# A change to a kernel

A Trainium2 kernel in raw Bass. Each change is traced through the code before it is run; then its result is given, and at the end why.

## The inputs

From the reference program:

~~~python
kernel_name = 'mk_conv_preact_d4_conv_nchw384_r2_eb9fee'
~~~

The reference program's inputs, by name, type and shape:

~~~text
x: float32 [2, 192, 64, 64]
L0_conv_w_qkv: float32 [576, 192]
L0_conv_w_dw3: float32 [576, 1, 3, 3]
L0_conv_w_dw5: float32 [576, 1, 5, 5]
L0_conv_w_dw7: float32 [576, 1, 7, 7]
L0_conv_w_pconv: float32 [576, 1728]
L0_conv_w_proj: float32 [192, 192]
L0_conv_temperature: float32 [8, 1, 1]
L0_conv_attn_scales: float32 [3]
L1_conv_w_qkv: float32 [576, 192]
L2_conv_W_proj: float32 [416, 192]
L2_conv_b_proj: float32 [416]
L2_conv_A_log: float32 [192, 16]
L2_conv_D: float32 [192]
L2_conv_dt_bias: float32 [192]
L2_conv_W_out: float32 [192, 192]
L2_conv_b_out: float32 [192]
L3_conv_w: float32 [192, 1, 7, 7]
L3_conv_b: float32 [192]
~~~

## The kernel

This version passes the check below. Parts that the changes do not touch are left out, as marked.

~~~python
import concourse.bass as bass
from concourse import mybir
from contextlib import ExitStack
F32 = mybir.dt.float32
BF16 = mybir.dt.bfloat16
F16 = mybir.dt.float16
ALU = mybir.AluOpType
ACT = mybir.ActivationFunctionType
AX = mybir.AxisListType.X
B, C, H, W = 2, 192, 64, 64
HW = H * W
HC = C // 2
QKV = 3 * C
# ... lines 14 to 20 left out
BLOCKS = 128
TAPROWS = 56
YS = 3
MD = 3 * PHASES
PLANE = 18 * 8
PITCH = 4 * PLANE
PITCH0 = 4 * BLOCKS
TAPS0 = 2 * MD
SHIFTED = [0, 1, 2, 5, 6, 7]
BP = 8
UPB = BP // 2
NBATCH = QKV // (2 * BP)
NK = 14
# ... lines 34 to 69 left out
def linear(nc, out, wa, wc, o0, t, src, n0, n):
    last = None
    if t < 2:
        lo = 64 * t
        nc.tensor.matmul(out, wa[:, o0:o0 + 128], src[:, t, n0:n0 + n], start=True, stop=False)
        return nc.tensor.matmul(out, wc[lo:lo + 64, o0:o0 + 128], src[lo:lo + 64, 2, n0:n0 + n], start=False, stop=True)
    for b in range(B):
        lo = 64 * b
        nc.tensor.matmul(out[lo:lo + 64], wa[:, o0 + 128:o0 + 192], src[:, b, n0:n0 + n], start=True, stop=False)
    for b in range(B):
        lo = 64 * b
        last = nc.tensor.matmul(out[lo:lo + 64], wc[lo:lo + 64, o0 + 128:o0 + 192], src[lo:lo + 64, 2, n0:n0 + n],
                                start=False, stop=True)
    return last
def build(nc, inp, out):
    with ExitStack() as ctx:
        SIZE = 53100
        mem = ctx.enter_context(nc.sbuf_tensor("mem", [128, SIZE], F32))
        ps = ctx.enter_context(nc.psum_tensor("ps", [128, 8, 512], F32))
        n_sem = [0]
        def sem(name):
            n_sem[0] += 1
            return ctx.enter_context(nc.semaphore(f"{name}_{n_sem[0]}"))
        sem.norm_steps = [0]
        sem.product = [sem(n) for n in ("product_weights_high_part", "product_weights_low_part", "product_x_high_part",
                                        "product_x_low_part", "product_in_psum", "product_added")]
        sem.product_uses = [0, 0]
        sem.attention = [sem(n) for n in ("attn_consts", "attn_chain", "attn_square_sums", "attn_roots", "attn_k_diagonal",
                                          "attn_k_broadcast", "attn_centred", "attn_exp")]
        sem.attention_steps = [0]
        sem.norm = ([sem("norm_x_loaded") for _ in range(NT)], sem("norm_consts"), sem("norm_moments"),
                    sem("norm_vector_chain"), sem("norm_averaged"), sem("norm_rooted"), sem("norm_var_ready"),
# ... lines 102 to 108 stand in the diff
        x2 = dram("x_after_1", [B, C, HW])
        xin = inp["x"].rearrange("b c h w -> b c (h w)")
        xout = out.rearrange("b c h w -> b c (h w)")
        ar = Arena(mem, SIZE)
        ident = ar.take(128)
# ... lines 114 to 121 left out
        layer0_depthwise(nc, sem, fresh(), ps, inp, xin, ident, base_d, d_dram, gacc)
        vpx = mem[:, SIZE - NT * HW:SIZE].bitcast(F16).rearrange("p (a f t c) -> p a f t c", a=2, f=PHASES, t=NT)
        early = Arena(mem, SIZE - NT * HW)
        early.at = early.size - 1400
        vt = mem[:, early.at - NT * HW:early.at].bitcast(F16).rearrange("p (a t n) -> p a t n", a=2, t=NT)
        early = (early.take(HH), early.take(2), early.take(3), early.take(HD, HD), early.take(HD), early.take(2, C),
                 early.take16(128, dt=F16))
        layer0_pointwise(nc, sem, fresh(), ps, inp, d_dram, gacc, vpx, early, ident)
        ar = fresh()
        xt = ar.take(NT, HW)
        keep = ar.at
        layer0_attention(nc, sem, fresh(), ps, inp, vpx, vt, early, ident, gacc, attn_w, xin, xt, stats)
        x2_stored = layer1(nc, sem, fresh(), ps, inp, xt, x2, ident, gacc, attn_w, stats)
        layer2(nc, sem, fresh(), ps, inp, xt, x2, x2_stored, ident, stats)
        layer3(nc, sem, fresh(), ps, inp, xt, xout, planes_d, conv_d, stats)
def group_norm(nc, sem, ar, ps, inp, layer, ident, xt, x_dram=None, dst=None, apply=True,
               more_sp=None, more_pool=None, ready_stats=None):
# ... lines 139 to 146 left out
    rs = ar.take(NT)
    t1 = ar.take(NT)
    nb = ar.take(NT)
    (loaded, consts, stat_done, chain, averaged, rooted, ready, normed) = sem.norm
    before = sem.norm_steps[0]
    steps = (NT * 8 if ready_stats is None else 0) + NT + 1 + 4 + 7
    sem.norm_steps[0] = before + steps
    stats = stats if ready_stats is None else ready_stats
    dst = xt if dst is None else dst
    L = layer
    if x_dram is not None:
        rest_loaded = [sem("norm_x_rest_loaded") for _ in range(2)]
    with nc.Block() as block:
        @block.sync
# ... lines 161 to 170 stand in the diff
            if more_sp is not None:
                more_sp(sp)
        if more_pool is not None:
            @block.gpsimd
            def _(pool):
                more_pool(pool)
        @block.vector
        def _(dve):
            n = [before]
            def step(ins):
                ins.then_inc(chain, 1)
                n[0] += 1
                dve.wait_ge(chain, n[0])
            for t in range(NT):
                if x_dram is not None and t < 2:
# ... lines 186 to 192 stand in the diff
            if n[0]:
                dve.wait_ge(chain, n[0])
            for t in range(NT):
                ins = nc.vector.bn_aggr(mv[:, t, :], stats[:, t * 8:t * 8 + 8, :].rearrange("p a b -> p (a b)"))
# ... lines 197 to 208 left out
            step(nc.vector.reciprocal(rs, sd))
            step(nc.vector.tensor_tensor(sd, rs, rs, ALU.mult))
            step(nc.vector.tensor_tensor(sd, sd, var, ALU.mult))
            step(nc.vector.tensor_scalar(sd, sd, -0.5, 1.5, ALU.mult, ALU.add))
            step(nc.vector.tensor_tensor(rs, rs, sd, ALU.mult))
            step(nc.vector.tensor_tensor(nb, gst[:, :, 0], rs, ALU.mult))
            step(nc.vector.tensor_scalar(nb, nb, -1.0, None, ALU.mult))
            if apply:
                nc.vector.tensor_scalar(dst[:, 0], xt[:, 0], rs[:, 0:1], nb[:, 0:1], ALU.mult, ALU.add).then_inc(normed[0], 1)
                nc.vector.tensor_scalar(dst[:, 1], xt[:, 1], rs[:, 1:2], nb[:, 1:2], ALU.mult, ALU.add).then_inc(normed[1], 1)
        @block.tensor
        def _(pe):
            pe.wait_ge(consts, 16 * (L + 2))
            pe.wait_ge(stat_done, L + 1)
            for t in range(NT):
                last = linear(nc, ps[:, t, 0:2], gm[:, 0:192], gm[:, 192:384], 0, t, mv, 0, 2)
# ... lines 225 to 234 stand in the diff
            if apply:
                nc.scalar.activation(dst[:, 2], xt[:, 2], ACT.Identity, bias=nb[:, 2:3],
                                     scale=rs[:, 2:3]).then_inc(normed[2], 1)
    return rs, nb
def layer0_depthwise(nc, sem, ar, ps, inp, xin, ident, base_d, d_dram, spare):
    xn = ar.take(NT, HW)
    norm_at = Arena(ar.mem, ar.at + 700)
    norm_at.at = ar.at
    ar.at += 700
    NM, NSTB, NWIN, NSTG, NTB = 5, 4, 3, 3, 3
    w = spare.rearrange("p a c -> p (a c)").rearrange("p (a c) -> p a c", a=2)
    stb = ar.take16(NSTB, 4, PITCH0, dt=F16)
    ext = ar.take16(len(SHIFTED), 4, PITCH0, dt=F16)
    win = ar.take16(NWIN, BP, PITCH0, dt=F16)
    WB = BP * YS * MD
    w32 = [ar.take(BP * TAPS0) for _ in range(NTB)]
    wh = [ar.take16(2 * WB + MD, dt=F16) for _ in range(2)]
    raw = ar.mem[:, ar.at:ar.at + NT * HW].rearrange("p (t n) -> p t n", t=NT)
    stg = [ar.take16(2 * BP, 4 * BLOCKS, dt=F16) for _ in range(NSTG)]
    pw = xn.rearrange("p t n -> p (t n)")[:, 0:NK * QKV].bitcast(F16).rearrange("p (a k n) -> p a k n", a=2, k=NK)
    pw32 = xn.rearrange("p t n -> p (t n)")[:, NK * QKV:NK * QKV + NK // 2 * QKV].rearrange("p (k n) -> p k n", n=QKV)
# ... lines 256 to 258 left out
    x_scalar = sem("l0_x_normalised_by_scalar")
    sem.first_rows = sem("l0_first_depthwise_rows_loaded")
    pw_in = sem("l0_pconv_weights_loaded")
    pw_hi = sem("l0_pconv_weights_high")
    pw_lo = sem("l0_pconv_weights_low")
    taps_cleared = sem("l0_taps_cleared")
# ... lines 265 to 271 stand in the diff
    base_stored = [sem("l0_base_stored") for _ in range(NSTB)]
    w_loaded = [sem("l0_taps_loaded") for _ in range(NTB)]
    w_hi = sem("l0_taps_high_part")
    w_lo = sem("l0_taps_low_part")
    win_loaded = [sem("l0_window_loaded") for _ in range(NWIN)]
# ... lines 277 to 280 left out
    def width(m):
        return 64 if m == 4 else 128
    def base_steps(n):
        m, k = n // BP, n % BP
        if m + 1 < NM and k < 4:
# ... lines 286 to 290 left out
    def stb_part(m, g, a, b):
        return stb[0:width(m), (8 * m + g) % NSTB, :, BLOCKS * (2 * a + b):BLOCKS * (2 * a + b) + BLOCKS]
    def shifts_to(m, g):
        return len(SHIFTED) * m + sum(q <= g for q in SHIFTED)
    def grid(v):
        return v.rearrange("p r (h y x) -> p (r h) y x", h=4, x=8)
    def base_psum(m, g, b):
        return ps[0:width(m), (2 * (g % 3) if m == 0 else 0) + b, :]
    def dense_taps(n):
        return (w32[n % NTB].rearrange("p (c s) -> p c s", s=TAPS0)[0:64 + TAPROWS, :, 0:MD],
                [wh[n % 2][0:64 + TAPROWS, a * WB:a * WB + WB].rearrange("p (c s) -> p c s", s=YS * MD)[:, :, 2 * MD:3 * MD] for a in range(2)])
    def edge_taps(n, q):
        size, pitch = 8 * (q + 1), MD + PHASES - 8 * (q + 1)
        at = MD + 16 * (0, 1, 3)[q]
        src = w32[n % NTB].rearrange("p (c s) -> p c s", s=TAPS0)[0:64 + TAPROWS, :, at:at + 2 * size]
        dst = [wh[n % 2][0:64 + TAPROWS, a * WB + PHASES * q:a * WB + PHASES * q + WB].rearrange("p (c s) -> p c s", s=YS * MD)
               [:, :, 0:2 * pitch].rearrange("p c (o s) -> p c o s", o=2)[:, :, :, 0:size] for a in range(2)]
        return src.rearrange("p c (o s) -> p c o s", o=2), dst
    NTAP = 4
    def dw_banks(u):
        return 2 + 2 * (u % 3)
    def stg_part(n, k, a):
        return stg[n % NSTG][0:MD, :, 256 * a:256 * a + 256].rearrange("p (t q) n -> p t q n", t=2)[:, :, 2 * k:2 * k + 2]
# ... lines 314 to 362 stand in the diff
                    sp.dma_start(d_dram[:, QKV * k + 2 * BP * n:QKV * k + 2 * BP * (n + 1)], stg[n % NSTG][PHASES * k:PHASES * (k + 1)]
                                 ).then_inc(d_stored[n % NSTG], 16)
            for g in range(8):
                store_base(0, g)
                if g:
                    store_shifted(0, g - 1)
            store_shifted(0, 7)
            wait_stored(0)
            for n in range(2):
                load_windows(n)
            for n in range(NBATCH):
                if n >= 1:
                    store_out(n - 1)
                if n + 2 < NBATCH:
                    if n >= 1:
                        sp.wait_ge(dw_sum, UPB * n)
                    if (n + 2) % BP == 0:
                        wait_stored((n + 2) // BP)
                    load_windows(n + 2)
                if n + NTB < NBATCH:
                    sp.wait_ge(w_lo, NTAP * (n + 1))
                    sp.wait_ge(w_hi, NTAP * (n + 1))
                    load_taps(sp, n + NTB)
# ... lines 386 to 388 left out
                for h in range(2):
                    if n == PW_AT + 3 * h:
                        sp.wait_ge(base_sum, 2 * 8 * NM)
# ... lines 392 to 395 left out
            for k in range(UPB):
                sp.wait_ge(dw_lo, UPB * n + k + 1)
                for q in range(3):
                    for t in range(2):
                        c0 = 2 * BP * n + BP * t + 2 * k
                        sp.dma_start(d_dram[:, QKV * q + c0:QKV * q + c0 + 2], stg[n % NSTG][PHASES * q:PHASES * (q + 1), BP * t + 2 * k:BP * t + 2 * k + 2]
# ... lines 402 to 405 left out
        def _(pe):
            def base(m, g):
# ... lines 408 to 414 left out
                c0, x = 128 * m, slice(512 * g, 512 * g + 512)
                for b in range(B):
                    nc.tensor.matmul(base_psum(m, g, b), w[:, 0, c0:c0 + width(m)], xn[:, b, x], start=True, stop=False)
                for b in range(B):
                    p = slice(64 * b, 64 * b + 64)
                    nc.tensor.matmul(base_psum(m, g, b), w[p, 1, c0:c0 + width(m)], xn[p, 2, x], start=False, stop=True).then_inc(base_sum, 1)
            def unit(n, k):
# ... lines 422 to 424 left out
                for pair in (2 * k, 2 * k + 1):
                    for o in (1, 0, 2):
                        lo, hi = 8 * (o == 0), BLOCKS - 8 * (o == 2)
                        for i, (a, xa) in enumerate(((0, 0), (1, 0), (0, 1))):
                            for t in range(2):
                                p = slice(64 * t, 64 * t + TAPROWS)
                                x = win[p, n % NWIN, pair, 2 * BLOCKS * xa:2 * BLOCKS * xa + 2 * BLOCKS]
                                x = x.rearrange("p (b n) -> p b n", b=B)[:, :, lo + 8 * (o - 1):hi + 8 * (o - 1)]
                                out = ps[0:MD, dw_banks(u) + t, 256 * (pair % 2):256 * (pair % 2) + 256]
                                c0 = a * WB + YS * MD * pair + MD * (0, 2, 1)[o]
                                ins = nc.tensor.matmul(out.rearrange("p (b n) -> p b n", b=B)[:, :, lo:hi], wh[n % 2][p, c0:c0 + MD], x,
# ... lines 436 to 438 left out
            for g in range(8):
                base(0, g)
            for n in range(NBATCH):
                for k in range(UPB):
# ... lines 443 to 449 stand in the diff
        @block.scalar
        def _(act):
            def base(m, g):
                j = 8 * m + g
# ... lines 454 to 468 stand in the diff
                    src, dst = edge_taps(n, q)
                    nc.scalar.copy(dst[0], src).then_inc(w_hi, 1)
            def unit(n, k):
                u = UPB * n + k
# ... lines 473 to 476 left out
            def normalise(g):
                o, x = by_phase(2, g)
                nc.scalar.activation(o, x, ACT.Identity, bias=nb[:, 2:3], scale=rs[:, 2:3]).then_inc(x_scalar, 1)
# ... lines 480 to 496 left out
                    nc.scalar.copy(pw[:, 0, NK // 2 * h:NK // 2 * (h + 1)], pw32).then_inc(pw_hi, 1)
        @block.gpsimd
        def _(pool):
            def shift(m, g):
# ... lines 501 to 507 stand in the diff
                    else:
                        src, dst = src[:, :, :, 1:8], dst[:, :, :, 0:7]
                    nc.gpsimd.tensor_copy(dst, src).then_inc(ext_done, 1)
            def split_taps(n):
                pool.wait_ge(w_hi, NTAP * (n + 1))
                src, dst = dense_taps(n)
                nc.gpsimd.tensor_tensor(dst[1], src, dst[0], ALU.subtract).then_inc(w_lo, 1)
                for q in range(3):
                    src, dst = edge_taps(n, q)
                    nc.gpsimd.tensor_tensor(dst[1], src, dst[0], ALU.subtract).then_inc(w_lo, 1)
            split_taps(0)
            pool.wait_ge(ext_cleared, 1)
            for g in range(8):
                shift(0, g)
            for n in range(NBATCH):
                if n + 1 < NBATCH:
                    split_taps(n + 1)
                for m, g in base_steps(n):
                    shift(m, g)
        @block.vector
        def _(dve):
# ... lines 529 to 537 left out
            def normalise(g):
                for t in range(2):
                    o, x = by_phase(t, g)
                    nc.vector.tensor_scalar(o, x, rs[:, t:t + 1], nb[:, t:t + 1], ALU.mult, ALU.add).then_inc(x_vector, 1)
# ... lines 542 to 547 left out
            for n in range(NBATCH):
# ... lines 549 to 552 left out
                if n in (PW_AT + 2, PW_AT + 5):
                    h = (n - PW_AT) // 3
                    dve.wait_ge(pw_hi, h + 1)
                    half = slice(NK // 2 * h, NK // 2 * (h + 1))
                    nc.vector.tensor_tensor(pw[:, 1, half], pw32, pw[:, 0, half], ALU.subtract).then_inc(pw_lo, 1)
def layer0_pointwise(nc, sem, ar, ps, inp, d_dram, gacc, vpx, early, ident):
    NSLOT = 3
    pw = ar.take16(2, NK, QKV, dt=F16)
    dbuf = ar.take16(NSLOT, NK * 1024, dt=F16)
# ... lines 562 to 566 left out
    assert ar.at <= ar.size - NT * HW - 1400
# ... lines 568 to 570 left out
    HALF = QKV // 2
# ... lines 572 to 575 left out
    sem.loads = [(d_loaded[k % NSLOT][k // NSLOT], 48 * ((NJ - 1 - k % NSLOT) // NSLOT + 1)) for k in range(2 * NSLOT)]
# ... lines 577 to 582 left out
    sem.wproj = sem("l0_wproj_loaded")
# ... lines 584 to 586 left out
    with nc.Block() as block:
        @block.sync
        def _(sp):
            for j in range(NJ):
                if j >= NSLOT:
                    sp.wait_ge(acc_done, 4 * (j - NSLOT + 1))
                for f in range(2):
                    src, dst = d_dram[2 * j + f], dbuf[:, j % NSLOT, :, 512 * f:512 * f + 512]
                    k0 = FIRST if j == 0 and f == 0 else 0
                    if k0:
                        sp.dma_start(dst[:, 0:k0], src[0:128 * k0].rearrange("(k p) n -> p k n", p=128)).then_inc(sem.first_rows, 16)
                    sp.dma_start(dst[:, k0:NK - 1], src[128 * k0:128 * (NK - 1)].rearrange("(k p) n -> p k n", p=128)).then_inc(d_loaded[j % NSLOT][f], 16)
                    for h in range(2):
                        sp.dma_start(dst[64 * h:64 * h + 64, NK - 1], src[128 * (NK - 1):3 * QKV]).then_inc(d_loaded[j % NSLOT][f], 16)
# ... lines 601 to 608 left out
        def _(pe):
            def pconv(i):
# ... lines 611 to 614 left out
                for k in range(NK):
                    if i == 0 and k == FIRST:
                        pe.wait_ge(d_loaded[0][0], 48)
                    for n, (a, wa) in enumerate(((0, 0), (0, 1), (1, 0))):
                        for h in range(2):
                            rows = slice(64 * h, 64 * h + 64) if k == NK - 1 else slice(0, 128)
# ... lines 621 to 644 left out
            for b in range(B):
                for x in range(2):
                    for h in range(2):
                        c0 = C * x + HC * h
                        ins = nc.tensor.matmul(ps[0:HC, 6, 4 * x + 2 * b + h:4 * x + 2 * b + h + 1], sqsum[:, b, c0:c0 + HC], ones,
# ... lines 650 to 668 left out
        def _(act):
            nc.scalar.copy(ident16, ident)
# ... lines 671 to 686 left out
def layer0_attention(nc, sem, ar, ps, inp, vpx, vt, early, ident, gacc, attn_w, xin, xt, stats):
    x_loaded = sem("l0_x_loaded")
    bm, temp, scl, tri, order, wp, ident16 = early
    attention(nc, sem, ar, ps, inp, ident, gacc, attn_w, 0, (bm, temp, scl, tri, order), (xt, xin, x_loaded), (vpx, vt, ident16))
# ... lines 691 to 706 left out
    def block_of(t, k):
        return xt[:, t, :].rearrange("p (y r x f) -> p y r x f", y=16, r=4, x=8)[:, :, k // 2, :, 4 * (k % 2):4 * (k % 2) + 4]
    product_block(nc, sem, ar, ps, "l0", None, mm, (0, C), 2 * C, xt, stats, x_wait=(x_loaded, 64),
                  parts=(vt[:, 0], vt[:, 1]), scale=1.0, block_of=block_of)
    assert ar.at <= ar.size - 2 * NT * HW - 1400
def attention(nc, sem, ar, ps, inp, ident, gacc, attn_w, layer, constants, load=None, turn=None):
# ... lines 713 to 737 left out
    P_ = slice(0, HC)
    def bc(v, shape):
        return v.to_broadcast(shape)
    with nc.Block() as block:
        @block.sync
        def _(sp):
            if load is not None:
                for t in range(NT):
                    for p0, b, c0, n in pieces(t):
                        sp.dma_start(load[0][p0:p0 + n, t, :], load[1][b, c0:c0 + n, :]).then_inc(load[2], 16)
# ... lines 748 to 780 left out
        def _(dve):
# ... lines 782 to 789 left out
            idb = bc(ident[P_, 0:HC].unsqueeze(1), [HC, BH, HC])
# ... lines 791 to 840 left out
def product_block(nc, sem, ar, ps, tag, src, w, ia, ic, xt, stats, x_from=None, x_to=None, x_wait=None, bias=None,
                  parts=None, scale=64.0, block_of=None):
    SCALE = scale
    NK = HW // 512
# ... lines 845 to 852 left out
    sem.product_uses[0] = use + 1
    sem.product_uses[1] = splits + (parts is None)
    k0, q0 = NK * splits, NT * NK * use
    if x_from is not None:
        bias_in = sem(f"{tag}_bias_added")
        loaded = [sem(f"{tag}_residual_loaded") for _ in range(2)]
# ... lines 859 to 865 left out
    with nc.Block() as program:
        @program.sync
        def _(sp):
            if x_from is not None:
                sp.wait_ge(x_wait[0], x_wait[1])
            for h in range(4):
                s = slice(1024 * h, 1024 * h + 1024)
                if x_from is not None:
                    if h >= 2:
                        sp.wait_ge(added, q0 + 2 * NT * (h - 1))
                    for t in range(NT):
                        for p0, b, c0, n in pieces(t):
                            sp.dma_start(xr[p0:p0 + n, h % 2, t], x_from[b, c0:c0 + n, s]).then_inc(loaded[h % 2], 16)
                elif x_to is not None:
                    sp.wait_ge(added, q0 + 2 * NT * (h + 1))
                    for t in range(NT):
                        for p0, b, c0, n in pieces(t):
                            sp.dma_start(x_to[b, c0:c0 + n, s], xt[p0:p0 + n, t, s]).then_inc(stored, 16)
# ... lines 884 to 917 left out
        def _(act):
            def high(k):
                if k >= 2:
                    act.wait_ge(summed, q0 + NT * (k - 1))
                nc.scalar.copy(x16[k % 2][:, 0], src[:, :, 512 * k:512 * k + 512]).then_inc(x_hi, 1)
# ... lines 923 to 938 left out
        def _(pool):
            for k in range(NK if parts is None else 0):
                pool.wait_ge(x_hi, k0 + k + 1)
                nc.gpsimd.tensor_tensor(x16[k % 2][:, 1], src[:, :, 512 * k:512 * k + 512], x16[k % 2][:, 0], ALU.subtract).then_inc(x_lo, 1)
        @program.vector
        def _(dve):
# ... lines 945 to 947 left out
            if x_from is None and x_wait is not None:
                dve.wait_ge(*x_wait)
            for k in range(NK):
                h = k // 2
                for t in range(NT):
# ... lines 953 to 960 left out
                    else:
                        dve.wait_ge(bias_in, NT * k + t + 1)
                        dve.wait_ge(loaded[h % 2], 64 * (h // 2 + 1))
# ... lines 964 to 968 left out
def layer1(nc, sem, ar, ps, inp, xt_, x2, ident, gacc, attn_w, stats):
    xn = ar.take(NT, HW)
    at = ar.at
    group_norm(nc, sem, ar, ps, inp, 1, ident, xt_, dst=xn, ready_stats=stats)
# ... lines 973 to 975 left out
    xt = ar.take(2, 2 * C)
# ... lines 977 to 993 left out
    with nc.Block() as block:
# ... lines 995 to 1045 left out
        def _(act):
            for k in range(NB):
                act.wait_ge(tsum, k + 1)
                nc.scalar.copy(xt[:, k % 2, :], ps[:, k % 2, 0:2 * C]).then_inc(tout, 1)
# ... lines 1050 to 1063 left out
    attention(nc, sem, ar, ps, inp, ident, gacc, attn_w, 1, (bm1,))
# ... lines 1065 to 1095 left out
def layer2(nc, sem, ar, ps, inp, xt, x2, x2_stored, ident, stats):
# ... lines 1097 to 1127 left out
    loaded = sem("l2_weights")
    sel_loaded = sem("l2_selector_loaded")
    selc = sem("l2_selector_ready")
    def load_weights(sp):
        sp.dma_start(stage[0:96, 0:NSEL * 128], inp["sel2"]).then_inc(sel_loaded, 16)
        for dst, src in ((wst[:, 0], inp["w2a"]), (wst[:, 1], inp["w2c"]), (woa, inp["wo2a"]), (woc, inp["wo2c"]),
                          (cols[:, 0:15], inp["cols2"]), (na, inp["alog2"]), (bias_s, inp["bcbias2"])):
            sp.dma_start(dst, src).then_inc(loaded, 16)
# ... lines 1136 to 1138 left out
    norm_at = Arena(ar.mem, ring_at)
    norm_at.at = at
    group_norm(nc, sem, norm_at, ps, inp, 2, ident, xt, more_sp=load_weights, more_pool=convert_selector, ready_stats=stats)
# ... lines 1142 to 1172 left out
    with nc.Block() as block:
# ... lines 1174 to 1240 left out
        def _(act):
# ... lines 1242 to 1249 left out
            act.wait_ge(loaded, 112)
# ... lines 1251 to 1273 left out
        def _(dve):
# ... lines 1275 to 1293 left out
            dve.wait_ge(loaded, 112)
# ... lines 1295 to 1329 left out
    py = ps[:, 6:8, :]
# ... lines 1331 to 1353 left out
    with nc.Block() as block:
        @block.sync
        def _(sp):
            def spread(dst, row, t, j, done):
                for h in range(2):
                    b = t if t < 2 else h
                    sp.dma_start(dst[64 * h:64 * h + 64], bc_d[b, row, j * CH:j * CH + CH].partition_broadcast(64)).then_inc(done, 16)
# ... lines 1361 to 1470 left out
        def _(dve):
# ... lines 1472 to 1497 left out
            def chunk(t, j, first=False, last=False):
                for n in range(N):
# ... lines 1500 to 1502 left out
                    if n == 1 and first and t:
                        add_y(t, 0, halves(y[:, t - 1, HW - CH:HW]), 2 * t)
# ... lines 1505 to 1524 left out
            add_y(NT - 1, NCH, halves(y[:, NT - 1, HW - CH:HW]), 2 * NT)
    ar.at = at
    bo = cols[:, 0:15].rearrange("p (t k) -> p t k", t=NT)[:, :, 4]
    product_block(nc, sem, ar, ps, "l2", y, wo, (0, 0), C, xt, stats, x_from=x2, x_wait=x2_stored, bias=bo)
def layer3(nc, sem, ar, ps, inp, xt, xout, planes_d, conv_d, stats):
    norm_at = Arena(ar.mem, ar.at + 700)
    norm_at.at = ar.at
# ... lines 1532 to 1534 left out
    WC = BP * YS * M3
    pl = ar.take16(2, TAPROWS * 2 * PLANE, dt=F16)
    cv = pl.rearrange("p a n -> p (a n)").bitcast(F32)[:, 0:NT * HW].rearrange("p (t n) -> p t n", t=NT)
    pl = pl.rearrange("p a (c r h n) -> p a c r h n", r=4, h=2, n=PLANE)
    wh = ar.take16(2, NB3 * WC, dt=F16)
    at = ar.at
    win = ar.take16(NW, BP, PITCH, dt=F16)
    end = ar.at
    ar.at = at
    w32 = [ar.take(3 * WC) for _ in range(2)]
    ar.at = max(ar.at, end)
    at = ar.at
    tmp = ar.take(HW)
# ... lines 1548 to 1551 left out
    used = sem.shifted[1]
    tap_in = sem.shifted[0][3:5]
# ... lines 1554 to 1560 left out
    shifted = sem("l3_shifted_planes")
    rows_done = sem("l3_mirrored_rows")
    stored = sem.shifted[0][0:NT]
# ... lines 1564 to 1566 left out
    NSTG = 4
# ... lines 1568 to 1582 left out
    def taps_of(n, q, o, t, a):
        c0 = (n * BP + q) * YS * M3 + o * M3
        return wh[64 * t:64 * t + TAPROWS, a, c0:c0 + M3]
    def bank(n):
        return 2 * (n % 4)
    def load_taps(sp, i):
        sp.dma_start(w32[i % 2][0:64 + TAPROWS], inp["wd3"][:, 3 * WC * i:3 * WC * (i + 1)]).then_inc(tap_in[i % 2], 16)
# ... lines 1590 to 1592 left out
    rs, nb = group_norm(nc, sem, norm_at, ps, inp, 3, None, xt, apply=False, more_sp=first_taps, ready_stats=stats)
    with nc.Block() as block:
        @block.sync
        def _(sp):
            sp.dma_start(bias, inp["b3"]).then_inc(bias_in, 16)
            for t in range(NT):
# ... lines 1599 to 1603 left out
                for p0, b, c0, n in pieces(t):
                    sp.dma_start(planes_d[b, c0:c0 + n].rearrange("c f n -> c (f n)"),
# ... lines 1606 to 1610 left out
            for n in range(NB3):
# ... lines 1612 to 1615 left out
                for t in range(2):
                    for b in range(B):
                        c0 = CB * n + BP * t
                        sp.dma_start(win[64 * t:64 * t + TAPROWS, n % NW, :, 2 * PLANE * b:2 * PLANE * b + 2 * PLANE],
                                     planes_d[b, c0:c0 + BP].rearrange("c f n -> f c n")).then_inc(win_in[n % NW], 16)
# ... lines 1621 to 1623 left out
            for t in range(NT):
# ... lines 1625 to 1627 left out
                for p0, b, c0, n in pieces(t):
                    sp.dma_start(cv[p0:p0 + n, t], conv_d[b, c0:c0 + n]).then_inc(conv_in[t], 16)
            for t in range(NT):
                for h in range(2):
                    s = slice(HW // 2 * h, HW // 2 * (h + 1))
                    sp.wait_ge(added, 8 * t + 4 * h + 4)
                    for p0, b, c0, n in pieces(t):
                        sp.dma_start(xout[b, c0:c0 + n, s], xt[p0:p0 + n, t, s]).then_inc(out_stored, 16)
            sp.wait_ge(out_stored, 128)
        @block.tensor
        def _(pe):
            for n in range(NB3):
# ... lines 1640 to 1645 left out
                for h in range(2):
                    for o in range(YS):
                        for i, (a, xa) in enumerate(((0, 0), (1, 0), (0, 1))):
                            for j in range(4):
                                for t in range(2):
                                    x = win[64 * t:64 * t + TAPROWS, n % NW, 4 * h + j].rearrange("p (b h n) -> p b h n", b=B, h=2)
# ... lines 1652 to 1657 left out
        def _(act):
            def normalise(t):
                for r in range(4):
                    if t:
                        act.wait_ge(x_lo, 4 * t - 3 + r)
                    nc.scalar.activation(phase_rows(r).rearrange("p f (y x) -> p f y x", x=8), natural(xt[:, t], r), ACT.Identity,
                                         bias=nb[:, t:t + 1], scale=rs[:, t:t + 1]).then_inc(x_norm, 1)
            def taps(i):
                act.wait_ge(tap_in[i % 2], used + 16 * (i // 2 + 1))
                nc.scalar.copy(wh[0:64 + TAPROWS, 0, 3 * WC * i:3 * WC * (i + 1)], w32[i % 2][0:64 + TAPROWS]).then_inc(tap_hi, 1)
            def shift_right(t):
                k = t % 2
                act.wait_ge(x_lo, 4 * (t + 1))
                nc.scalar.copy(grid(pl[:, k, 8:11])[:, :, :, 1:8], grid(pl[:, k, 5:8])[:, :, :, 0:7]).then_inc(shifted, 1)
# ... lines 1672 to 1688 left out
        def _(pool):
            def taps(i):
                pool.wait_ge(tap_hi, i + 1)
                s = slice(3 * WC * i, 3 * WC * (i + 1))
                q = slice(0, 64 + TAPROWS)
                nc.gpsimd.tensor_tensor(wh[q, 1, s], w32[i % 2][q], wh[q, 0, s], ALU.subtract).then_inc(tap_lo, 1)
# ... lines 1695 to 1697 left out
        def _(dve):
# ... lines 1699 to 1701 left out
            def rows(t):
                k = t % 2
                dve.wait_ge(shifted, 2 * (t + 1))
# ... lines 1705 to 1713 left out
            for t in range(NT):
# ... lines 1715 to 1723 left out
                V.tensor_copy(grid(pl[:, k, 11:14])[:, :, :, 0:7], grid(pl[:, k, 0:3])[:, :, :, 1:8]).then_inc(shifted, 1)
# ... lines 1725 to 1729 left out
            for t in range(NT):
                V.tensor_scalar(xt[:, t], xt[:, t], bias[:, t:t + 1], None, ALU.add).then_inc(biased, 1)
            for t in range(NT):
                dve.wait_ge(biased, t + 1)
                dve.wait_ge(conv_in[t], conv_base[t] + 16 * len(pieces(t)))
                for h in range(2):
                    for r in range(4):
                        x = natural(xt[:, t], r)[:, :, 8 * h:8 * h + 8]
                        V.tensor_tensor(x, flat(cv[:, t].rearrange("p (f r n) -> p f r n", f=8, r=4)[:, :, r])[:, :, 8 * h:8 * h + 8], x, ALU.add
                                        ).then_inc(added, 1)
def layouts(v):
# ... lines 1741 to 1746 stand in the diff
        return np.stack([w[0:128], w[0:128], np.concatenate([w[128:192], w[128:192]], 0)], 1)
# ... lines 1748 to 1756 stand in the diff
            place[0, q, m] = MD + 16 * (0, 1, 3)[q] + 8 * m
            place[2, q, 3 - q + m] = MD + 16 * (0, 1, 3)[q] + 8 * (q + 1) + 8 * m
    rows = [(0, p, r) for p in range(8) for r in range(4)]
    rows += [(-1, p, r) for p in (5, 6, 7) for r in range(4)] + [(1, p, r) for p in (0, 1, 2) for r in range(4)]
    for n, (s, p, r) in enumerate(rows):
        for o_, q, po, ro in np.ndindex(YS, 3, 8, 4):
            dy, dx, k = 4 * (o_ - 1) + r - ro, 8 * s + p - po, KS[q] // 2
# ... lines 1764 to 1770 stand in the diff
    o["wproj0"] = v["L0_conv_w_proj"].T.reshape(2, HC, C).transpose(1, 0, 2)
    o["head_mask"] = np.kron(np.eye(HH), np.ones((HD, 1))).astype(f)
    o["temperature_rows"] = np.repeat(v["L0_conv_temperature"].reshape(2, HH), HD, 1).T
    o["scales_rows"] = np.broadcast_to(v["L0_conv_attn_scales"], (HC, 3))
    o["tri"] = np.broadcast_to(np.triu(np.ones((HD, HD), f), 1), (HC, HD, HD))
    o["order_rows"] = np.broadcast_to(np.arange(HD, dtype=f), (HC, HD))
    w1 = v["L1_conv_w_qkv"]
    o["w1qk"] = w1[0:2 * C].T
    o["w1v"] = w1[2 * C:].reshape(2, HC, C).transpose(1, 0, 2)
    w2 = v["L2_conv_W_proj"].T
    o["w2a"], o["w2c"] = packed_rows(np.concatenate([w2, np.zeros((C, 32), f)], 1))
    o["wo2a"], o["wo2c"] = packed_rows(v["L2_conv_W_out"].T)
    bp = v["L2_conv_b_proj"]
    five = np.stack([bp[0:C], bp[C:2 * C], v["L2_conv_dt_bias"], v["L2_conv_D"], v["L2_conv_b_out"]], 1)
    o["cols2"] = packed_vec(five).reshape(128, 15)
    half = np.concatenate([bp[2 * C:], np.zeros(32, f)])
    o["bcbias2"] = np.concatenate([half, half]).reshape(128, 1)
    o["alog2"] = packed_vec(v["L2_conv_A_log"])
    sel = np.zeros((3, 32, NT, len(VECTOR_STATES), 128), f)
# ... lines 1790 to 1794 left out
    o["sel2"] = sel.reshape(96, -1)
    w3 = v["L3_conv_w"][:, 0].reshape(C // (2 * BP), 2, BP, 7, 7)
    wd3 = np.zeros((64 + TAPROWS, C // (2 * BP), BP, YS, PHASES), f)
    for n, (s, p, r) in enumerate(rows):
        for o_, po, ro in np.ndindex(YS, 8, 4):
# ... lines 1800 to 1803 left out
    o["wd3"] = wd3.reshape(64 + TAPROWS, C // 2 * YS * PHASES)
    o["b3"] = packed_vec(v["L3_conv_b"])
    return o
def kernel(**inputs):
    import numpy as np
# ... lines 1809 to 1812 left out
    for name, a in layouts({k: np.asarray(a) for k, a in inputs.items()}).items():
        a = np.ascontiguousarray(a)
        arrays[f"in_{name}"] = a
        aps[name] = nc.dram_tensor(f"in_{name}", a.shape, mybir.dt.from_np(a.dtype), kind="ExternalInput").ap()
    res = nc.dram_tensor("out_0", (B, C, H, W), F32, kind="ExternalOutput").ap()
# ... lines 1818 to 1820 left out
~~~

## The check

Each version is built for the chip and then run in the instruction-level simulator with its race detector on. The run must end, and the outputs must be finite and agree with the reference within bounds. A version can fail by a data race, a semaphore race, a deadlock, NaN or inf, wrong values, a read of memory that it has not written, or a refusal by the build. The simulator fills memory that was never written with NaN and refuses most reads of bytes that still belong to an earlier tile.

## Change 1, to the kernel above

~~~diff
--- before.py
+++ after.py
@@ -102,7 +102,7 @@
                     [sem("norm_tile_done") for _ in range(NT)])
         def dram(name, shape):
             return nc.dram_tensor(name, shape, F32).ap()
-        base_d = nc.dram_tensor("base_phases", [TAPROWS, QKV, PITCH0], F16).ap()
+        base_d = nc.dram_tensor("base_phases", [2, 64, QKV // 2, PITCH0], F16).ap()
         d_dram = nc.dram_tensor("depthwise_out", [PHASES, 3 * QKV, 4 * BLOCKS], F16).ap()
         planes_d = nc.dram_tensor("l3_planes", [B, C, TAPROWS, 2 * PLANE], F16).ap()
         conv_d = dram("l3_conv", [B, C, HW])
@@ -161,10 +161,10 @@
         def _(sp):
             if x_dram is not None:
                 for t in range(2):
-                    sp.dma_start(xt[:, t, :], x_dram[t, 0:128, :]).then_inc(loaded[t], 16)
+                    sp.dma_start(xt[:, t, :], x_dram[:, t]).then_inc(loaded[t], 16)
                 for h in range(2):
                     s = slice(HW // 2 * h, HW // 2 * (h + 1))
-                    sp.dma_start(xt[0:64, 2, s], x_dram[0, 128:192, s]).then_inc(rest_loaded[h], 16)
+                    sp.dma_start(xt[:, 2, s], x_dram[:, 2, s]).then_inc(rest_loaded[h], 16)
             if L == 0:
                 sp.dma_start(ident, inp["ident"]).then_inc(consts, 16)
             sp.dma_start(gm, inp["gmat"]).then_inc(consts, 16)
@@ -186,7 +186,7 @@
                     dve.wait_ge(loaded[t], 16)
                 for k in range(8 if ready_stats is None else 0):
                     if t == 2 and k % 4 == 0:
-                        dve.wait_ge(rest_loaded[k // 4], 32)
+                        dve.wait_ge(rest_loaded[k // 4], 16)
                     last = nc.vector.bn_stats(stats[:, t * 8 + k, :], xt[:, t, 512 * k:512 * k + 512])
                     last.then_inc(chain, 1)
                     n[0] += 1
@@ -225,10 +225,6 @@
             last.then_inc(averaged, 1)
         @block.scalar
         def _(act):
-            if x_dram is not None:
-                for h in range(2):
-                    s = slice(HW // 2 * h, HW // 2 * (h + 1))
-                    act.dma_start(xt[64:128, 2, s], x_dram[1, 128:192, s]).then_inc(rest_loaded[h], 16)
             act.wait_ge(ready, L + 1)
             nc.scalar.activation(sd, var, ACT.Sqrt).then_inc(rooted, 1)
             act.wait_ge(chain, before + steps)
@@ -265,7 +261,7 @@
     ext_cleared = sem("l0_shifted_cleared")
     ext_done = sem("l0_base_shifted")
     ext_stored = [sem("l0_shifted_stored") for _ in SHIFTED]
-    sem.shifted = (ext_stored, 16 * NM)
+    sem.shifted = (ext_stored, 32 * NM)
     base_sum = sem("l0_base_in_psum")
     base_hi = sem("l0_base_high_part")
     base_lo = sem("l0_base_low_part")
@@ -314,49 +310,46 @@
     def dw_psum(u):
         return ps[0:MD, dw_banks(u):dw_banks(u) + 2, :].rearrange("p t (q n) -> p t q n", q=2)
     def load_taps(sp, n):
-        for t in range(2):
-            sp.dma_start(w32[n % NTB][64 * t:64 * t + TAPROWS], inp["wd"][TAPROWS * t:TAPROWS * (t + 1), n * BP * TAPS0:(n + 1) * BP * TAPS0]
-                         ).then_inc(w_loaded[n % NTB], 16)
+        sp.dma_start(w32[n % NTB], inp["wd"][:, n * BP * TAPS0:(n + 1) * BP * TAPS0]).then_inc(w_loaded[n % NTB], 16)
     def first_loads(sp):
         sp.dma_start(w, inp["wbase"]).then_inc(base_loaded, 16)
-        sp.wait_ge(taps_cleared, NTB)
         for n in range(NTB):
             load_taps(sp, n)
     def clear(pool):
-        for k in range(NTB):
-            nc.gpsimd.memset(w32[k][32:64], 0.0).then_inc(taps_cleared, 1)
-        pool.wait_ge(taps_cleared, NTB)
         for k in range(2):
             for a in range(2):
                 nc.gpsimd.memset(wh[k][:, a * WB:a * WB + WB + MD * a].bitcast(F32), 0.0).then_inc(taps_cleared, 1)
         nc.gpsimd.memset(ext.rearrange("p s r n -> p (s r n)").bitcast(F32), 0.0).then_inc(ext_cleared, 1)
-    rs, nb = group_norm(nc, sem, norm_at, ps, inp, 0, ident, raw, x_dram=xin, apply=False, more_sp=first_loads, more_pool=clear)
+    rs, nb = group_norm(nc, sem, norm_at, ps, inp, 0, ident, raw, x_dram=inp["x_rows"], apply=False, more_sp=first_loads, more_pool=clear)
     def by_phase(t, g):
         return (xn[:, t, 512 * g:512 * g + 512].rearrange("p (r y x) -> p r y x", r=4, y=16),
                 raw[:, t].rearrange("p (y r x f) -> p f r y x", y=16, r=4, x=8)[:, g])
     with nc.Block() as block:
         @block.sync
         def _(sp):
+            def base_rows(m, t, row):
+                return base_d[t, row:row + 4, 64 * m:64 * m + width(m) // 2].rearrange("r c n -> c r n")
+            def half(v, m, t):
+                return v[width(m) // 2 * t:width(m) // 2 * (t + 1)]
             def store_base(m, g):
                 j = 8 * m + g
                 sp.wait_ge(base_lo, 2 * j + 2)
-                sp.dma_start(base_d[4 * g:4 * g + 4, 128 * m:128 * m + width(m)].rearrange("r c n -> c r n"),
-                             stb[0:width(m), j % NSTB]).then_inc(base_stored[j % NSTB], 16)
+                for t in range(2):
+                    sp.dma_start(base_rows(m, t, 4 * g), half(stb[:, j % NSTB], m, t)).then_inc(base_stored[j % NSTB], 16)
             def store_shifted(m, g):
                 if g in SHIFTED:
                     row = 32 + 4 * (g - 5) if g >= 5 else 44 + 4 * g
                     sp.wait_ge(ext_done, shifts_to(m, g))
-                    sp.dma_start(base_d[row:row + 4, 128 * m:128 * m + width(m)].rearrange("r c n -> c r n"),
-                                 ext[0:width(m), SHIFTED.index(g)]).then_inc(ext_stored[SHIFTED.index(g)], 16)
+                    for t in range(2):
+                        sp.dma_start(base_rows(m, t, row), half(ext[:, SHIFTED.index(g)], m, t)).then_inc(ext_stored[SHIFTED.index(g)], 16)
             def wait_stored(m):
                 for slot in range(NSTB):
-                    sp.wait_ge(base_stored[slot], 32 * (m + 1))
+                    sp.wait_ge(base_stored[slot], 64 * (m + 1))
                 for slot in range(len(SHIFTED)):
-                    sp.wait_ge(ext_stored[slot], 16 * (m + 1))
+                    sp.wait_ge(ext_stored[slot], 32 * (m + 1))
             def load_windows(n):
-                slot, c0 = n % NWIN, 2 * BP * n
-                for t in range(2):
-                    sp.dma_start(win[64 * t:64 * t + TAPROWS, slot], base_d[:, c0 + BP * t:c0 + BP * t + BP]).then_inc(win_loaded[slot], 16)
+                src = base_d.rearrange("t r c n -> (t r) c n")[:, BP * n:BP * n + BP]
+                sp.dma_start(win[:, n % NWIN], src).then_inc(win_loaded[n % NWIN], 16)
             def store_out(n):
                 sp.wait_ge(dw_lo, UPB * (n + 1))
                 for k in range(3):
@@ -443,7 +436,7 @@
                     for m, g in base_before(n, k):
                         base(m, g)
                     if k == 0:
-                        pe.wait_ge(win_loaded[n % NWIN], 32 * (n // NWIN + 1))
+                        pe.wait_ge(win_loaded[n % NWIN], 16 * (n // NWIN + 1))
                         pe.wait_ge(w_hi, NTAP * (n + 1))
                         pe.wait_ge(w_lo, NTAP * (n + 1))
                     unit(n, k)
@@ -454,15 +447,15 @@
                 for b in range(B):
                     act.wait_ge(base_sum, 2 * j + b + 1)
                     if b == 0 and j >= NSTB:
-                        act.wait_ge(base_stored[j % NSTB], 16 * (j // NSTB))
+                        act.wait_ge(base_stored[j % NSTB], 32 * (j // NSTB))
                         act.wait_ge(ext_done, shifts_to((j - NSTB) // 8, (j - NSTB) % 8))
                     nc.scalar.copy(stb_part(m, g, 0, b), base_psum(m, g, b).rearrange("p (r n) -> p r n", r=4)).then_inc(base_hi, 1)
             def taps(n):
-                act.wait_ge(w_loaded[n % NTB], 32 * (n // NTB + 1))
+                act.wait_ge(w_loaded[n % NTB], 16 * (n // NTB + 1))
                 if n >= 2:
                     act.wait_ge(dw_sum, UPB * (n - 1))
                 else:
-                    act.wait_ge(taps_cleared, NTB + 2 * (n + 1))
+                    act.wait_ge(taps_cleared, 2 * (n + 1))
                 src, dst = dense_taps(n)
                 nc.scalar.copy(dst[0], src).then_inc(w_hi, 1)
                 for q in range(3):
@@ -501,7 +494,7 @@
                 if g in SHIFTED:
                     pool.wait_ge(base_lo, 2 * (8 * m + g) + 2)
                     if m:
-                        pool.wait_ge(ext_stored[SHIFTED.index(g)], 16 * m)
+                        pool.wait_ge(ext_stored[SHIFTED.index(g)], 32 * m)
                     src, dst = grid(stb[0:width(m), (8 * m + g) % NSTB]), grid(ext[0:width(m), SHIFTED.index(g)])
                     if g >= 5:
                         src, dst = src[:, :, :, 0:7], dst[:, :, :, 1:8]
@@ -1741,6 +1734,8 @@
     import numpy as np
     f = np.float32
     o = {"x": v["x"], "ident": np.eye(128, dtype=f)}
+    x = v["x"].reshape(B, C, HW)
+    o["x_rows"] = np.stack([x[0, 0:128], x[1, 0:128], np.concatenate([x[0, 128:192], x[1, 128:192]], 0)], 1)
     def packed_rows(w):
         return w[0:128], np.concatenate([w[128:192], w[128:192]], 0)
     def packed_vec(w):
@@ -1748,9 +1743,10 @@
     g = np.kron(np.eye(32), np.full((6, 6), 1.0 / 6.0)).astype(f)
     o["gmat"] = np.concatenate(packed_rows(g), 1)
     wq = v["L0_conv_w_qkv"].T
-    o["wbase"] = np.stack(packed_rows(wq), 1)
+    tiles = [np.arange(m, min(m + 128, QKV)).reshape(-1, 2, BP).transpose(1, 0, 2).reshape(-1) for m in range(0, QKV, 128)]
+    o["wbase"] = np.stack(packed_rows(wq[:, np.concatenate(tiles)]), 1)
     dws = [v["L0_conv_w_dw3"][:, 0], v["L0_conv_w_dw5"][:, 0], v["L0_conv_w_dw7"][:, 0]]
-    wd = np.zeros((2, TAPROWS, QKV // 2, TAPS0), f)
+    wd = np.zeros((2, 64, QKV // 2, TAPS0), f)
     place = {(1, q, ro): 32 * q + 8 * ro for q in range(3) for ro in range(4)}
     for q in range(3):
         for m in range(q + 1):
@@ -1764,7 +1760,7 @@
             if max(abs(dy), abs(dx)) <= k:
                 for t in range(2):
                     wd[t, n, :, place[o_, q, ro] + po] = dws[q].reshape(-1, 2, BP, *dws[q].shape[1:])[:, t, :, dy + k, dx + k].reshape(-1)
-    o["wd"] = wd.reshape(2 * TAPROWS, QKV // 2 * TAPS0)
+    o["wd"] = wd.reshape(128, QKV // 2 * TAPS0)
     pT = v["L0_conv_w_pconv"].T
     pT = np.concatenate([pT, pT[-64:]], 0)
     o["pw"] = pT.reshape(NK, 128, QKV).transpose(1, 0, 2)
~~~

### Trace

**Step 1. The hunks in order.**
1. `base_d` goes from `[TAPROWS, QKV, PITCH0]` to `[2, 64, QKV // 2, PITCH0]`, F16, DRAM.
2. `group_norm` loads x from a host-packed `[128, 3, HW]` array; the rest halves are single DMAs, so the `rest_loaded` wait drops from 32 to 16, and the scalar DMAs go.
3. `sem.shifted` carries `32 * NM`.
4. `load_taps` becomes one 128-row DMA into `w32`; the `w32[k][32:64]` memsets and their waits go.
5. `x_dram=inp["x_rows"]`.
6. `store_base` and `store_shifted` issue two DMAs each; `wait_stored` uses 64 and 32.
7. `load_windows` is one DMA into all 128 partitions of `win`.
8. Waits: `win_loaded` 16, `base_stored` 32, `w_loaded` 16, `taps_cleared` 2(n+1), `ext_stored` 32m.
9. Host layouts: `x_rows`, permuted `wbase` and `wd` padded to 64 rows per half.

**Step 2. x loading.** Does the packed array match the old placement? `np.stack([...], 1)` of three [128, 4096] arrays gives [128, 3, 4096]. `x_dram[:, t]` is [128, 4096], equal to `x[t, 0:128]` for t = 0, 1. Plane 2 has batch 0's channels 128..191 on rows 0..63 and batch 1's on rows 64..127, as the removed pair of DMAs placed them. Each `rest_loaded[h]` gets one DMA, 16; vector waits 16 at k = 0 and k = 4. Each semaphore has one DMA, so 16 means complete. The key exists because `kernel` makes a tensor for every item of `layouts`.

**Step 3. Taps.** Does `w32` lose initialised rows when the memset goes? `dense_taps` reads `[0:64 + TAPROWS]`, that is partitions 0..119, including 56..63. The new DMA writes all 128 partitions from `wd`, and `wd = np.zeros((2, 64, ...))` makes rows 56..63 zero. The memset was what the removed `sp.wait_ge(taps_cleared, NTB)` guarded, so that wait goes with it. NBATCH = 576/16 = 36, and 36 * BP = 288 = QKV // 2, so the last slice ends at the tensor's end. `w_loaded[n % 3]` gains 16 per load: n = 0 waits 16, n = 3 waits 32, n = 35 waits 16 * 12 = 192. Slot 2 receives twelve loads. Reload n + 3 still follows `w_lo` and `w_hi`. These agree.

**Step 4. `taps_cleared`.** Four `wh` memsets increment it: two for k = 0, then two for k = 1. Scalar waits 2 for n = 0 and 4 for n = 1. The old order was the same with an offset of three. The counts match what was removed.

**Step 5. Channel order.** Does `base_d[t, row, c]` hold the channel that batch n uses? For m = 0, `arange(0, 128).reshape(8, 2, 8).transpose(1, 0, 2)` puts channels 16b + i on columns 8b + i, and channels 16b + 8 + i on 64 + 8b + i. Thus output partitions 64t + 8b + i hold channel 16b + 8t + i. `half` takes partitions 64t..64t+63 and `base_rows` puts them at c = 64m + 8b + i. Batch n = 8m + b reads c = 8n..8n+7, channels 16n + 8t + i, the order of `wd`. For m = 4, width is 64, the halves are 32 partitions and c runs 256..287; the host tile is reshaped (4, 2, 8), also halves of 32. The values used are right.

**Step 6. Store counts.** For one m, slot s of `stb` gets g = s and g = s + 4, two DMAs each: 4 * 16 = 64, matching `64 * (m + 1)`. Scalar at j = 4 waits 32, both halves of j = 0; at j = 20 it waits 160, five earlier uses; at j = 39 it waits 288, nine uses. The j store cannot issue before that wait passes, because `base_lo` follows the scalar copy, so no later DMA can fill the count. `ext_stored` gains 32 per m; pool waits 32m and five tiles total 160 = `32 * NM`. Layer 3 takes `used = sem.shifted[1]` as its offset, so `tap_in` waits 160 + 16. The left-out definition of `conv_base` cannot be checked here.

**Step 7. Window reuse.** Is a slot overwritten while in use? Load n + 2 goes to slot (n + 2) % 3 = (n - 1) % 3 after `sp.wait_ge(dw_sum, UPB * n)`, when batches to n - 1 are summed. At n = 1, load 3 overwrites slot 0 after dw_sum 4. PE waits 16 for n = 0, 32 for n = 3 and 192 for n = 35, one DMA each time. The order is sound. At n + 2 = 8, `wait_stored(1)` runs first, and the last is `wait_stored(4)` at n + 2 = 32.

**Step 8. Which DRAM rows have a writer?** `load_windows` now has
`src = base_d.rearrange("t r c n -> (t r) c n")[:, BP * n:BP * n + BP]`
and writes `win[:, n % NWIN]`, so it reads all 64 rows of each half. `store_base` writes rows 4g..4g+3 for g = 0..7: rows 0..31. `store_shifted` writes `32 + 4 * (g - 5)` for g = 5, 6, 7: rows 32..43; and `44 + 4 * g` for g = 0, 1, 2: rows 44..55. Each half therefore has rows 0..55 written. Rows 56..63 of both halves have no printed writer. `base_d` is a fresh internal tensor, not an input, and the host zero padding touches `wd` only.

So the first load, n = 0, reads rows 56..63 and 120..127 of the flattened view: 16 rows * 8 channels * 512 F16 values, none written. The old tensor had just 56 rows and each DMA copied 56.

**Step 9. Do those bytes reach arithmetic?** PE takes `p = slice(64 * t, 64 * t + TAPROWS)`, partitions 0..55 and 64..119. The junk sits on 56..63 and 120..127, so on values alone the output stays right. The DMA itself still reads unwritten memory, filled with NaN, and copies it to `win`. The check names such a read as a failure whether or not its result is used. The left-out lines 114 to 121 might touch `base_d`, but no change there is shown and the old shape had no such rows.

**Step 10. Weighing.** Counts, placement and reuse agree. The one fault is the first `load_windows(0)` reading sixteen unwritten DRAM rows, on every schedule and before any output. It should be reported as an unwritten read; if the simulator lets a DMA copy pass unchecked, the version would pass, since no compute operand covers those partitions. A NaN report on the way is the nearer alternative.

Verdict before the run: it reads memory that it has not written, or goes out of bounds (chance of passing: 35 in 100).

### Result

The version produced NaN or inf.

~~~text
NonfiniteError: base_phases has 65536 nan elements, 12.5%
~~~

## Trying a fix

Steps 8 and 9 found this. The message's 65536 elements are step 8's sixteen unwritten rows * 8 channels * 512 in `base_phases`, and 12.5% is that share of the 524288 elements read by `load_windows(0)`. A repair must write rows 56..63 of both halves before that load.

~~~diff
--- before.py
+++ after.py
@@ -316,4 +316,8 @@
         for n in range(NTB):
             load_taps(sp, n)
+        sp.wait_ge(ext_cleared, 1)
+        for t in range(2):
+            pad = base_d[t, TAPROWS:64].rearrange("r c n -> (r c) n").rearrange("(p k) n -> p k n", p=128)
+            sp.dma_start(pad, ext.rearrange("p s r n -> p (s r) n")[:, 0:18]).then_inc(win_loaded[NWIN - 1], 16)
     def clear(pool):
         for k in range(2):
@@ -362,4 +366,5 @@
             store_shifted(0, 7)
             wait_stored(0)
+            sp.wait_ge(win_loaded[NWIN - 1], 32)
             for n in range(2):
                 load_windows(n)
@@ -437,5 +442,5 @@
                         base(m, g)
                     if k == 0:
-                        pe.wait_ge(win_loaded[n % NWIN], 16 * (n // NWIN + 1))
+                        pe.wait_ge(win_loaded[n % NWIN], 16 * (n // NWIN + 1) + (32 if n % NWIN == NWIN - 1 else 0))
                         pe.wait_ge(w_hi, NTAP * (n + 1))
                         pe.wait_ge(w_lo, NTAP * (n + 1))
@@ -511,4 +516,5 @@
             split_taps(0)
             pool.wait_ge(ext_cleared, 1)
+            pool.wait_ge(win_loaded[NWIN - 1], 32)
             for g in range(8):
                 shift(0, g)
~~~

Each pad has 8 * 288 = 2304 rows of 512, or 18 per partition, within the 24 cleared rows of `ext`. Pool waits 32 before shifting into `ext`, and sync waits 32 before any window load. Slot 2 then counts from 32, which the PE wait adds; no semaphore is added. The single window DMA stays. The remaining risks are the new rearranged views, a left-out user of a touched count, and a second fault hidden until now. Chance of passing: 83 in 100.

The patched version passed the check.

The run confirms that the zero stores remove the NaN report and that the slot 2 counts pass; the patched version was not run on a chip, and no hunk ran alone. It only quiets the check: products never use the padding. Pool's first shifts now wait for the two pad stores, which read `ext`. "A repair must write rows 56..63" is too strong: `load_windows` could instead copy `TAPROWS` rows per half, giving up the single DMA.

## Why change 1 failed

The deciding rule is the stated check: memory never written holds NaN, and a DMA's source counts even when no product uses it. In the passing kernel `base_d` had `TAPROWS` rows, all written, and each window DMA copied just those.

On a chip only the checker's objection applies, by the code: the junk lands in `win` partitions 56..63 and 120..127, while the matmuls read `slice(64 * t, 64 * t + TAPROWS)`, 0..55 and 64..119. The repair thus silences the check rather than curing a wrong result (chip not run).

The trace in hindsight. The cause was found, but the predicted report was not the one given. Step 8 decided it. Step 10 is false in "It should be reported as an unwritten read"; the true report is a `NonfiniteError` for `base_phases`, which the same step held only as the nearer alternative. Step 6 left `conv_base` open and step 9 left lines 114 to 121 open; the message settles the latter, since nothing had written those rows. The patched version keeps the channel order and the store counts, which supports steps 5 and 6; of step 7's window counts it raises only those of slot 2, by 32.

To carry over. When a DRAM scratch tensor is padded so that one DMA can fill all partitions, list its written rows against the rows the DMA reads: host zero padding of another tensor does not fill it, and rows no matmul uses still fail this check.
